# A change to a kernel

A Trainium2 kernel in raw Bass. Each change is traced through the code before it is run; then its result is given, and at the end why.

## The inputs

From the reference program:

~~~python
kernel_name = 'mk_metaformer_d2_conv_nchw128_r4_c515b0'
~~~

The reference program's inputs, by name, type and shape:

~~~text
x: float32 [4, 32, 28, 28]
L0_conv_w_shift1: float32 [32, 32, 1, 1]
L0_conv_w_add1: float32 [32, 32, 1, 1]
L0_conv_bn1_gamma: float32 [32]
L0_conv_bn1_beta: float32 [32]
L0_conv_bn1_mean: float32 [32]
L0_conv_bn1_var: float32 [32]
L0_conv_w_shift2: float32 [32, 32, 3, 3]
L0_conv_w_add2: float32 [32, 32, 3, 3]
L0_conv_bn2_gamma: float32 [32]
L0_conv_bn2_beta: float32 [32]
L0_conv_bn2_mean: float32 [32]
L0_conv_bn2_var: float32 [32]
L0_ffn_ffn_w1: float32 [33, 19, 32, 128]
L0_ffn_ffn_b1: float32 [33, 19, 128]
L0_ffn_ffn_w2: float32 [33, 19, 128, 32]
L0_ffn_ffn_b2: float32 [33, 19, 32]
L0_ffn_wq: float32 [33, 19, 32, 32]
L0_ffn_wk: float32 [33, 19, 32, 32]
L0_ffn_wv: float32 [33, 19, 32, 32]
L0_ffn_wo: float32 [33, 19, 32, 32]
L0_ffn_attn_mask: bool [33, 19]
L0_ffn_ffn_mask: bool [33, 19]
L1_conv_w1: float32 [32, 32, 3, 3]
L1_conv_b1: float32 [32]
L1_conv_w2: float32 [32, 32, 3, 3]
L1_conv_b2: float32 [32]
L1_conv_s_in: float32 [1]
L1_conv_s_a1: float32 [1]
L1_conv_s_a2: float32 [1]
L1_ffn_sigma: float32 [16]
L1_ffn_phi: float32 [1024, 16]
L1_ffn_M_u: float32 [4, 3, 32, 32]
L1_ffn_M_phi_plus: float32 [4, 16, 32, 32]
L1_ffn_M_phi_minus: float32 [4, 16, 32, 32]
L1_ffn_log_weights: float32 [4]
L1_ffn_gumbel: float32 [4]
~~~

## The kernel

This version passes the check below. Parts that the changes do not touch are left out, as marked.

~~~python
from contextlib import ExitStack
import concourse.bass as bass
from concourse import mybir
F32 = mybir.dt.float32
BF16 = mybir.dt.bfloat16
I32 = mybir.dt.int32
U32 = mybir.dt.uint32
U8 = mybir.dt.uint8
ALU = mybir.AluOpType
ACT = mybir.ActivationFunctionType
AX = mybir.AxisListType
ds = bass.ds
P = 128
NIMG, C, SIDE = 4, 32, 28
T = SIDE * SIDE
QU = T // 4
HT = T // 2
# ... lines 18 to 23 stand in the diff
OPW = 1024
QT, NQ = 112, 7
NK = 16
NPH = T // 2
# ... lines 28 to 35 left out
PC = dict(g=0, be=2, mu=4, va=6, cb=8, sc=10, lw=13, gu=17, sg=21, n=25)
_c, CC = 0, {}
for _n, _w in (("bones", 128), ("vsel", 32), ("spread", 512), ("eps5", 1), ("eps6", 1), ("head", 0), ("ident", 128), ("nident", 128), ("sel1", 256), ("sel2", 256), ("corr", 128),
               ("perm", 128), ("zero", 128), ("ones", 128), ("dsel", 128), ("dmask", 1),
               ("iota", 4), ("blk4", NB), ("opw", NOPS)):
    CC[_n] = _c
    _c += _w
CC["n"] = _c
def on_scalar(c8, cg=0):
    return c8 in (1, 4, 6)
RG = 5
CQ = 8
NG = CQ + 9 * CQ
ON_ACT = [on_scalar(g % CQ) for g in range(NG)]
ACT_UPTO = [sum(ON_ACT[:g]) for g in range(NG + 1)]
DVE_UPTO = [g - a for g, a in enumerate(ACT_UPTO)]
# ... lines 52 to 68 left out
def build(nc, x, par, con, ws1, wa1c, wa1r, ws2, wa2c, wa2r, amt, fmt, fwa, fwb, aw,
          cw1, cw2, phe, pho, mpp, mpm, mu, out):
    with ExitStack() as ctx:
        def sb(name, shape, dt=F32):
            return ctx.enter_context(nc.sbuf_tensor(name, shape, dt))
        def sem(name):
            return ctx.enter_context(nc.semaphore(name))
        PS = ctx.enter_context(nc.psum_tensor("PS", [P, 8, 512], F32))
        X = sb("X", [P, T]); XN = sb("XN", [P, T])
        TMP = sb("TMP", [P, NIMG * PS_ * PS_])
        XC, SQ, SD, RS = (TMP[:, n * T:n * T + T] for n in range(4))
        SDC = sb("SDC", [P, QU]); RSC = sb("RSC", [P, QU]); Y1 = sb("Y1", [P, T])
        H1P = sb("H1P", [P, PADF]); S2P = sb("S2P", [P, PADF])
        Y2R = TMP[:, :].rearrange("p (b t) -> p b t", b=NIMG)
        X1 = sb("X1", [P, T]); HSUM = sb("H", [P, PS_ * SIDE]); H = HSUM[:, 0:T]
        pool_ = sb("pool_", [P, 2 * NQ * T + NK * (NPH + 1)])
        RING = pool_[:, 0:RG * NIMG * T].rearrange("p (n b t) -> p n b t", n=RG, b=NIMG)
        arena = pool_[:, 0:2 * NQ * T]
        HO = pool_[:, 2 * NQ * T:].rearrange("p (k t) -> p k t", k=NK)
        HIDT = arena[:, 0:4 * T].rearrange("p (n t) -> p n t", n=8)
        UEV = arena[:, 0:4 * T].rearrange("p (n t) -> p n t", n=8)
        HE = sb("HE", [P, NK, NPH])
        QZ = sb("QZ", [P, 4, T])
# ... lines 92 to 97 stand in the diff
        AMT = sb("AMT", [P, NOPS * NB], U8); FMT = sb("FMT", [P, NOPS * NB], U8)
        AMF = HSUM[:, 0:NOPS * NB]; KEYT = sb("KEYT", [P, NOPS * NB])
        LOOK = sb("LOOK", [P, NOPS * NB]); NEXT = sb("NEXT", [P, NOPS]); CAND = sb("CAND", [P, NOPS]); MX8 = sb("MX8", [P, 8])
        KMAX = sb("KMAX", [P, 1]); PREV = sb("PREV", [P, 1])
        KINT = sb("KINT", [P, 1], I32); PINT = sb("PINT", [P, 1], I32)
        W1R = sb("W1R", [P, HID + 1]); W2S = sb("W2S", [P, C + 1])
        B2C = sb("B2C", [P, 1])
        B1S = W2S[:, C:C + 1]; B2S = W1R[:, HID:HID + 1]
        W4R = sb("W4R", [P, 4, C])
        VT = sb("VT", [P, NIMG, NQ * C])
        TOPS = sb("TOPS", [P, NQ, NIMG]); REST = sb("REST", [P, NQ, NIMG])
        MB = sb("MB", [P, NQ, P], BF16); MROW = sb("MROW", [P, T], BF16)
        IDB = sb("IDB", [P, QT], BF16); MINUS = sb("MINUS", [P, QT], BF16)
        CEN = sb("CEN", [P, P])
        XS9 = Y1
# ... lines 113 to 116 left out
        RISE = arena[:, 0:2 * NIMG * HT].rearrange("p (n b t) -> p n b t", n=2, b=NIMG)
        APART = arena[:, 8 * HT:9 * HT]
        ACC = arena[:, PR * NIMG * QC[0]:(PR + 1) * NIMG * QC[0]].rearrange("p (b t) -> p b t", b=NIMG)
        CW1 = sb("CW1", [P, 9 * P]); CW2 = sb("CW2", [P, 9 * P])
        CQ1 = sb("CQ1", [P, 9 * P], BF16); CQ2 = sb("CQ2", [P, 9 * P], BF16)
# ... lines 122 to 124 left out
        NMG = sb("NMG", [P, 1])
        WMX = sb("WMX", [P, 2]); WRW = sb("WRW", [P, 2]); QS = sb("QS", [P, 24])
        MPP = sb("MPP", [P, 4, P]); MPM = sb("MPM", [P, 4, P]); MSC = sb("MSC", [P, 4, P])
        ASEG = sb("ASEG", [P, 2, 4, P]); MUR = sb("MUR", [P, 4, 96]); MUS = sb("MUS", [P, 4, 96])
        MUL = sb("MUL", [P, 4, C]); ULAG = QZ
        WSM = sb("WSM", [P, 48]); WIX = sb("WIX", [P, 8], U32)
        UPZ = CW1[:, 0:2 + 1024]
        URV = CW2[:, 0:1024]
        def con_(name, w=None, rows=P):
            a = CC[name]
            return CON[0:rows, a:a + (w or P)]
        def par_(name, i=0, w=1):
            return PAR[:, PC[name] + i:PC[name] + i + w]
        def half(ap, h):
# ... lines 139 to 144 stand in the diff
        def bank(b, w=HT, rows_=slice(0, P)):
            return PS[rows_, b, 0:w]
        def window(tap):
            v = Y2R.rearrange("p b (r c) -> p b r c", r=PS_)
            return v[:, :, tap // 3:tap // 3 + SIDE, tap % 3:tap % 3 + SIDE]
        def inner(b0, h, n=2):
            v = Y2R.rearrange("p b (r c) -> p b r c", r=PS_)
            return v[:, b0:b0 + n, 1 + h * HROWS:1 + h * HROWS + HROWS, 1:1 + SIDE]
        def grid(ap):
            return ap.rearrange("p (a b) -> p a b", b=SIDE)
        SEL = {True: con_("sel1", 256).rearrange("p (c m) -> p c m", c=CQ),
               False: con_("sel2", 256).rearrange("p (c m) -> p c m", c=CQ)}
# ... lines 157 to 163 stand in the diff
            "key_chain key_ready row_done decided "
            "ffn_wa ffn_wb att_w ffn_h1 hid_act hid_dve ffn_out ffn_h bias_kept att_proj keys_done q_done v_proj v_done "
            "sc_rise sc_done rise_out top_go st_done top_step top_split top_rows row_act row_dve exp_done acc_done den_done pv_done num_out den_out att_scaled att_wo att_h "
# ... lines 167 to 172 left out
        def _(sp):
            sp.dma_start(half(X, 0), half(x, 0)).then_inc(s["x_in"], 16)
            for q, rows_ in by_image(par, PC["n"], 0, PC["cb"]):
                sp.dma_start(PAR[q, 0:PC["cb"]], rows_).then_inc(s["par_in"], 16)
            sp.dma_start(PAR[:, PC["cb"]:], par[:, PC["cb"]:]).then_inc(s["par_in"], 16)
            sp.dma_start(WS1N, bass.AP(ws1.tensor, 0, [[C * P + C, NIMG], [P, C], [1, C]])).then_inc(s["wa1_in"], 16)
            sp.dma_start(WA1[:, :], bass.AP(wa1c.tensor, 0, [[CQ, 4], [C, C], [1, CQ]])).then_inc(s["wa1_in"], 16)
            for b in range(NIMG):
                for g in range(4):
                    sp.dma_start(WS2N[32 * b + 8 * g:32 * b + 8 * g + 8, :, :],
                                 bass.AP(ws2.tensor, (32 * g + 8 * b) * 9 * P + C * b, [[9 * P, 8], [P, 9], [1, C]])).then_inc(s["ws2_in"], 16)
            for q, rows_ in by_image(con, CC["n"], CC["dmask"], 1):
                sp.dma_start(DMK[q, :], rows_).then_inc(s["sum_in"], 16)
# ... lines 186 to 198 stand in the diff
            chosen = sp.alloc_register("sp_chosen")
            def fetch():
                sp.load(raw, KINT[0:1, 0:1], bass_reorder=False)
# ... lines 202 to 218 left out
            def step(c):
                n = sp.snap(chosen, min_val=1, max_val=NB)
                sp.wait_ge(s["decided"], n + 1)
                sp.sem_inc(s["sp_woke"], 1)
# ... lines 223 to 233 left out
        def _(g):
            hd = CC["head"]
            g.dma_start(CON[:, 0:QU], con[:, 0:QU]).then_inc(s["con_mean"], 16)
            g.dma_start(CON[:, QU:hd], con[:, QU:hd]).then_inc(s["con_head"], 16)
# ... lines 238 to 249 stand in the diff
                g.dma_start(MUR[32 * b:32 * b + 32, :, :], mu).then_inc(s["mst_in"], 16)
            g.dma_start(CW1[:, :], cw1).then_inc(s["cw_in"], 16)
            g.dma_start(CW2[:, :], cw2).then_inc(s["cw_in"], 16)
            g.wait_ge(s["ws2_in"], 256)
            for tap in range(9):
                g.tensor_copy(WS2[:, tap, :].rearrange("p (n m) -> p n m", n=4),
                              WS2N[:, tap, :].unsqueeze(1).to_broadcast([P, 4, C])).then_inc(s["ws_rep"], 1)
            g.memset(MB[:, :, :], 0.0).then_inc(s["zeroed"], 1)
# ... lines 258 to 269 stand in the diff
            g.memset(URV, 0.0).then_inc(s["zeroed"], 1)
        @block.scalar
        def _(a):
            def norm(k, eps):
                for h in range(2):
                    if k == 0:
                        a.wait_ge(s["ln_cent"], h + 1)
                    else:
# ... lines 278 to 284 stand in the diff
            norm(0, "eps6")
            a.wait_ge(s["par_in"], 80)
            a.activation(BN[:, 0:2], par_("va", 0, 2), ACT.Sqrt, bias=con_("eps5", 1)).then_inc(s["bn_sd"], 1)
            a.activation(WSM[:, 36:40], par_("sg", 0, 4), ACT.Sqrt).then_inc(s["sg_ready"], 1)
            a.wait_ge(s["sg_ready"], 1)
            a.activation(WSM[:, 40:44], WSM[:, 36:40], ACT.Sqrt).then_inc(s["sg_ready"], 1)
            a.wait_ge(s["w_chain"], 2)
            a.activation(WSM[:, 8:12], WSM[:, 4:8], ACT.Exp, accum_out=WSM[:, 12:13]).then_inc(s["wexp"], 1)
            a.activation(WSM[:, 44:45], con_("eps6", 1), ACT.Sqrt)
            for h in range(2):
                a.wait_ge(s["c1_done"], h + 1)
                a.activation(Y1R[:, 0:2, h * HT:h * HT + HT], PS[:, 4 - 4 * h:6 - 4 * h, 0:HT], ACT.Copy).then_inc(s["y1_ready"], 1)
            a.wait_ge(s["y1_ready"], 2)
            a.wait_ge(s["y1_dve"], 2)
            a.wait_ge(s["wa1_in"], 32)
            for g in range(CQ):
                if ON_ACT[g]:
                    if g >= RG:
# ... lines 303 to 312 stand in the diff
            a.wait_ge(s["c2_done"], 1)
# ... lines 314 to 320 stand in the diff
                if n == CQ:
                    for h in range(2):
                        a.wait_ge(s["s2_done"], h + 1)
                        a.activation(rows(S2P, h, 1, 1), grid(bank(4 + h)), ACT.Copy).then_inc(s["s2_ready"], 1)
                if n == 52:
                    a.wait_ge(s["u_mixed"], 4)
                    for lag in range(3):
                        q = slice(32 * lag, 32 * lag + 32)
                        a.activation(MUL[q, :, :], MUS[q, :, C * lag:C * lag + C], ACT.Copy).then_inc(s["d_ready"], 1)
                if n in (63, 66):
                    i = (n - 63) // 3
                    a.wait_ge(s["cq_chain"], 2 * i + 2)
                    a.activation((CQ1, CQ2)[i][:, :], (CW1, CW2)[i][:, :], ACT.Identity, bias=NMG[:, 0:1]).then_inc(s["cq_done"], 1)
                if ON_ACT[g]:
# ... lines 335 to 342 stand in the diff
            code = a.alloc_register("a_code"); na = a.alloc_register("a_na"); nf = a.alloc_register("a_nf")
            a.load(code, KINT[0:1, 0:1], bass_reorder=False)
            a.reg_mov(code, a.snap(code) & (OPW - 1))
# ... lines 346 to 348 left out
            def step(c):
                with a.If((c & 1) > 0):
                    k = a.snap(na, min_val=0, max_val=NB)
                    for h in range(2):
                        a.wait_ge(s["att_proj"], k * 4 + (h + 3))
                        a.activation(half(QT_, h), bank(h), ACT.Copy).then_inc(s["q_done"], 1)
                    a.activation(WSM[:, 44:45], con_("eps6", 1), ACT.Exp)
                    for j in range(NQ):
                        for p in range(2):
# ... lines 358 to 360 left out
                            a.activation(RISE[0:QT, j % 2, 2 * p:2 * p + 2, :], PS[0:QT, 4 + 2 * p:6 + 2 * p, 0:HT],
                                         ACT.Relu).then_inc(s["rise_out"], 1)
                    a.wait_ge(s["v_proj"], k + 1)
                    a.activation(VT[0:QT, :, :], PS[0:QT, 4:8, 0:C * NQ], ACT.Copy).then_inc(s["v_done"], 1)
                    a.wait_ge(s["top_rows"], k * 2 + 1)
                    a.activation(MROW[:, 0:QC[0]], bank(6, QC[0]), ACT.Copy).then_inc(s["row_act"], 1)
                    def sums_out(ch):
                        a.wait_ge(s["pv_done"], k * 14 + (NQ * ch + NQ))
                        a.activation(NUM[:, Q0[ch]:Q0[ch] + QC[ch]], bank(6, QC[ch]), ACT.Copy).then_inc(s["num_out"], 1)
                    for st in range(2 * NQ):
                        ch = st // NQ
                        for pair in range(2):
                            u = 2 * st + pair
# ... lines 374 to 379 left out
                            a.activation(PT[0:QT, st % PR, 2 * pair:2 * pair + 2, 0:QC[ch]],
                                         PS[0:QT, 2 * (u % 3):2 * (u % 3) + 2, 0:QC[ch]], ACT.Exp, scale=SCALE).then_inc(s["exp_done"], 1)
# ... lines 382 to 385 left out
                    a.activation(H[:, 0:QC[0]], bank(0, QC[0]), ACT.Copy).then_inc(s["att_h"], 1)
                    a.reg_add(na, na, 1)
                with a.If((c & 2) > 0):
# ... lines 389 to 392 left out
                    for u in range(0, 8, 2):
                        a.wait_ge(s["ffn_h1"], k * 8 + (u + 1))
                        a.activation(HIDT[:, u, :], bank(u), ACT.Relu, bias=B1S).then_inc(s["hid_act"], 1)
                    a.wait_ge(s["bias_kept"], k + 1)
                    for h in range(2):
                        a.wait_ge(s["ffn_out"], k * 2 + (h + 1))
                        a.activation(half(H, h), bank(h), ACT.Identity, bias=B2C[:, :]).then_inc(s["ffn_h"], 1)
# ... lines 400 to 406 left out
            a.activation(WSM[:, 44:45], con_("eps6", 1), ACT.Sqrt)
            norm(2, "eps6")
            for i in range(2):
                for h in range(2):
                    a.wait_ge(s["cc_done"], 2 * i + h + 1)
                    a.activation(half(SQ, h), bank(4 + h), ACT.Relu, bias=QS[:, 10 + i:11 + i],
# ... lines 413 to 415 left out
            a.activation(UT[:, 0:4, :], PS[:, 4, 0:512].rearrange("p (i m) -> p i m", i=4), ACT.Copy).then_inc(s["ut_act"], 1)
            a.wait_ge(s["zeroed"], 5)
            a.wait_ge(s["ln_out"], 8)
            a.activation(UPZ[:, 2:2 + T], URV[:, 1023:1023 - T:-1], ACT.Copy).then_inc(s["u_plain"], 1)
            for u in range(0, 64, 2):
# ... lines 421 to 423 left out
                a.activation(UEV[:, u % 8, :], bank(u % 6), ACT.Copy).then_inc(s["uev_act"], 1)
        @block.vector
        def _(v):
            nln = 0
            nb = 1
            def bl(ins):
                nonlocal nb
# ... lines 431 to 448 stand in the diff
                        v.wait_ge(s["ln_mean"], h + 1)
                        v.tensor_tensor(half(XC, h), half(src, h), bank(h), ALU.subtract).then_inc(s["ln_cent"], 1)
                    else:
                        v.wait_ge(s["ln_sq"], 2 * k + h + 1)
                        v.tensor_copy(half(XC, h), bank(h)).then_inc(s["ln_cent"], 1)
# ... lines 454 to 460 stand in the diff
                    v.wait_ge(s["ln_bc"], 2 * k + h + 1)
                    v.tensor_tensor(dst(h), half(XC, h), bank(h), ALU.mult).then_inc(s["ln_out"], 1)
            nw = 0
# ... lines 464 to 468 left out
            def gates():
                v.wait_ge(s["par_in"], 80)
                wl(v.tensor_tensor(WSM[:, 0:4], par_("lw", 0, 4), par_("gu", 0, 4), ALU.add))
                v.tensor_reduce(WSM[:, 13:14], WSM[:, 0:4], AX.X, ALU.max).then_inc(s["bn_chain"], 1)
                v.wait_ge(s["bn_chain"], 1)
                wl(v.tensor_scalar(WSM[:, 4:8], WSM[:, 0:4], WSM[:, 13:14], None, ALU.subtract))
            v.memset(XC[:, 0:QU], 0.0).then_inc(s["idle_src"], 1)
            v.memset(NMG[:, :], -MAGIC)
            v.memset(WSM[:, 16:24], -1.0).then_inc(s["w_fill"], 1)
            v.wait_ge(s["x_in"], 16)
            v.wait_ge(s["x_low_in"], 16)
            norm(0, X, lambda h: half(XN, h), gates)
            for h in range(2):
                v.wait_ge(s["c1_done"], h + 1)
                v.tensor_copy(Y1R[:, 2:4, h * HT:h * HT + HT], PS[:, 6 - 4 * h:8 - 4 * h, 0:HT]).then_inc(s["y1_dve"], 1)
            v.wait_ge(s["y1_ready"], 2)
            v.wait_ge(s["y1_dve"], 2)
            v.wait_ge(s["wa1_in"], 32)
            for g in range(CQ):
# ... lines 488 to 496 stand in the diff
            b4 = con_("blk4", NB, 1).unsqueeze(1).to_broadcast([1, NOPS, NB])
            kt = KEYT[0:1, :].rearrange("p (o b) -> p o b", o=NOPS)
            lk = LOOK[0:1, :].rearrange("p (o b) -> p o b", o=NOPS)
            def look_ahead():
                v.tensor_tensor(lk, b4, PREV[0:1, :].unsqueeze(2).to_broadcast([1, NOPS, NB]), ALU.is_lt)
                v.drain()
                v.tensor_tensor(lk, lk, kt, ALU.mult)
                v.drain()
                v.tensor_reduce(NEXT[0:1, :], lk, AX.X, ALU.max)
                v.drain()
                v.tensor_tensor(NEXT[0:1, :], NEXT[0:1, :], con_("opw", NOPS, 1), ALU.add)
# ... lines 508 to 515 left out
            v.wait_ge(s["con_in"], 16)
            wl(v.reciprocal(WSM[:, 14:15], WSM[:, 12:13]))
            wl(v.tensor_scalar(WSM[:, 16:20], WSM[:, 8:12], WSM[:, 14:15], None, ALU.mult))
# ... lines 519 to 521 left out
            wl(v.tensor_scalar(WSM[:, 28:32], con_("iota", 4), WSM[:, 15:16], None, ALU.is_equal))
            wl(v.tensor_tensor(WSM[:, 32:36], WSM[:, 28:32], WSM[:, 16:20], ALU.subtract))
            v.tensor_tensor(WSM[:, 24:28], WSM[:, 32:36], WSM[:, 16:20], ALU.add).then_inc(s["w_soft"], 1)
# ... lines 525 to 530 left out
            def widest():
                v.wait_ge(s["wmx_rows"], 1)
                v.tensor_reduce(WRW[0:1, :], PS[0:1, 0, 0:256].rearrange("p (a b) -> p a b", a=2), AX.X, ALU.max).then_inc(s["wmx_row"], 1)
            def scales():
                v.wait_ge(s["wmx_bc"], 1)
                ql(v.tensor_scalar(QS[:, 0:2], PS[:, 1, 0:2], 1.0 / 127.0, None, ALU.mult))
                v.reciprocal(QS[:, 2:4], QS[:, 0:2]).then_inc(s["q_sc"], 1)
# ... lines 538 to 544 left out
            def box(step):
                if step == 0:
                    v.wait_ge(s["s2_ready"], 2)
                    v.tensor_tensor(hs, y2[:, :, 0:SIDE], y2[:, :, 1:1 + SIDE], ALU.add).then_inc(s["xs9_chain"], 1)
                else:
                    v.wait_ge(s["xs9_chain"], step)
                if step == 1:
                    v.tensor_tensor(hs, hs, y2[:, :, 2:2 + SIDE], ALU.add).then_inc(s["xs9_chain"], 1)
                if step == 2:
                    v.tensor_tensor(xs, hs[:, 0:SIDE, :], hs[:, 1:1 + SIDE, :], ALU.add).then_inc(s["xs9_chain"], 1)
                if step == 3:
                    v.tensor_tensor(xs, xs, hs[:, 2:2 + SIDE, :], ALU.add).then_inc(s["xs9_ready"], 1)
# ... lines 557 to 561 left out
            def mixers(par_i, step):
                v.wait_ge(s["d_chain"], nd)
                if step == 0:
                    v.wait_ge(s["mst_in"], 16 * 6)
# ... lines 566 to 571 left out
                if step == 2:
                    dl(v.tensor_scalar(ASEG[:, par_i, 0, :], MSC[:, 0, :], WSM[:, 24:25], None, ALU.mult))
                if step > 2:
                    i = step - 2
                    dl(v.scalar_tensor_tensor(ASEG[:, par_i, i, :], MSC[:, i, :], WSM[:, 24 + i:25 + i], ASEG[:, par_i, i - 1, :],
                                              ALU.mult, ALU.add))
            def u_mixers(i):
                v.wait_ge(s["u_mixed"], i)
                if i == 0:
                    v.tensor_scalar(MUS[:, 0, :], MUR[:, 0, :], WSM[:, 24:25], None, ALU.mult).then_inc(s["u_mixed"], 1)
                else:
                    v.scalar_tensor_tensor(MUS[:, i, :], MUR[:, i, :], WSM[:, 24 + i:25 + i], MUS[:, i - 1, :],
                                           ALU.mult, ALU.add).then_inc(s["u_mixed"], 1)
            def quantised(i, step):
                src = (CW1, CW2)[i]
                if step == 0:
                    v.wait_ge(s["q_sc"], 1)
                    v.tensor_scalar(src[:, :], src[:, :], QS[:, 2 + i:3 + i], -128.0, ALU.mult, ALU.max).then_inc(s["cq_chain"], 1)
                if step == 1:
                    v.wait_ge(s["cq_chain"], 2 * i + 1)
                    v.tensor_scalar(src[:, :], src[:, :], 127.0, MAGIC, ALU.min, ALU.add).then_inc(s["cq_chain"], 1)
            def biases():
                ql(v.tensor_scalar(QS[:, 14:16], QS[:, 14:16], -2.0 ** 31, 2.0 ** 31, ALU.max, ALU.min))
                ql(v.tensor_scalar(QS[:, 16:18], QS[:, 14:16], MAGIC, -MAGIC, ALU.add, ALU.add))
                ql(v.tensor_tensor(QS[:, 18:20], QS[:, 14:16], QS[:, 14:16], ALU.mult))
                ql(v.tensor_scalar(QS[:, 18:20], QS[:, 18:20], 2.0 ** 44, None, ALU.is_lt))
                ql(v.tensor_tensor(QS[:, 16:18], QS[:, 16:18], QS[:, 14:16], ALU.subtract))
                ql(v.tensor_tensor(QS[:, 16:18], QS[:, 16:18], QS[:, 18:20], ALU.mult))
                ql(v.tensor_tensor(QS[:, 16:18], QS[:, 16:18], QS[:, 14:16], ALU.add))
                ql(v.tensor_tensor(QS[:, 10:12], QS[:, 16:18], QS[:, 8:10], ALU.mult))
            v.wait_ge(s["mask_in"], 32)
# ... lines 603 to 606 left out
                ins.then_inc(s["key_chain"], 1)
                v.wait_ge(s["key_chain"], nk)
            for step in range(6):
                mixers(0, step)
# ... lines 611 to 619 stand in the diff
                if n == 20:
                    widest()
                if n == 32:
# ... lines 623 to 635 left out
                if n in (50, 52):
                    quantised(0, (n - 50) // 2)
                if n in (54, 56):
# ... lines 639 to 646 stand in the diff
            kl(v.tensor_tensor(af, af, b4, ALU.mult))
            v.tensor_tensor(kt, kt, af, ALU.add).then_inc(s["key_ready"], 1)
            v.memset(PREV[0:1, :], 1e6).then_inc(s["key_ready"], 1)
            v.wait_ge(s["key_ready"], 2)
            look_ahead()
            for h in range(2):
                v.wait_ge(s["h2_ready"], h + 1)
                v.tensor_tensor(half(XC, h), half(SQ, h), half(XN, h), ALU.add).then_inc(s["x1_tmp"], 1)
                v.wait_ge(s["x1_tmp"], h + 1)
                v.scalar_tensor_tensor(half(X1, h), half(XC, h), 0.0, half(X, h), ALU.max, ALU.add).then_inc(s["x1_ready"], 1)
            v.wait_ge(s["x1_ready"], 2)
            norm(1, X1, lambda h: half(H, h))
            def decide(count):
                v.wait_ge(s["row_done"], count)
                row = PS[0:1, 6, 0:NOPS]
                v.tensor_reduce(KMAX[0:1, :], row, AX.X, ALU.max)
                v.drain()
                v.scalar_tensor_tensor(CAND[0:1, :], row, KMAX[0:1, :], NEXT[0:1, :], ALU.is_equal, ALU.mult)
                v.drain()
                v.tensor_reduce(KMAX[0:1, :], CAND[0:1, :], AX.X, ALU.max)
# ... lines 667 to 669 left out
            def residual():
                v.tensor_tensor(X[:, :], X1[:, :], H[:, :], ALU.add).then_inc(s["x2_ready"], 1)
# ... lines 672 to 681 left out
            def step(c):
                past()
                look_ahead()
                with v.If((c & 1) > 0):
                    k = v.snap(na, min_val=0, max_val=NB)
                    v.wait_ge(s["att_proj"], k * 4 + 1)
                    v.tensor_copy(half(KEYS, 0), bank(2)).then_inc(s["keys_done"], 1)
                    v.drain()
                    v.wait_ge(s["att_proj"], k * 4 + 2)
                    v.tensor_tensor(APART, bank(3), half(KEYS, 0), ALU.subtract).then_inc(s["keys_done"], 1)
                    v.tensor_copy(half(KEYS, 1), bank(3)).then_inc(s["keys_done"], 1)
                    for j in range(NQ):
                        for b in range(NIMG):
# ... lines 695 to 698 left out
                            v.tensor_tensor_reduce(RISE[0:QT, j % 2, b, :], PS[0:QT, b, 0:HT], RISE[0:QT, j % 2, b, :], 1.0, -3.4e38,
                                                   ALU.add, ALU.max, TOPS[0:QT, j, b:b + 1]).then_inc(s["top_step"], 1)
# ... lines 701 to 711 left out
                    def added(ch, i):
# ... lines 713 to 716 left out
                        v.tensor_tensor(ACC[0:QT, :, 0:w], PT[0:QT, (st - 1) % PR, :, 0:w] if i == 1 else ACC[0:QT, :, 0:w],
                                        PT[0:QT, st % PR, :, 0:w], ALU.add).then_inc(s["acc_done"], 1)
# ... lines 719 to 727 left out
                    v.tensor_tensor(NUM[:, 0:QC[0]], NUM[:, 0:QC[0]], DEN[:, 0:QC[0]], ALU.mult).then_inc(s["att_scaled"], 1)
# ... lines 729 to 734 left out
                    v.tensor_tensor(H[:, QC[0]:T], DEN[:, QC[0]:T], bank(1, QC[1]), ALU.mult).then_inc(s["att_h"], 1)
                    v.reg_add(na, na, 1)
                with v.If((c & 2) > 0):
# ... lines 738 to 741 left out
                    for u in range(1, 8, 2):
                        v.wait_ge(s["ffn_h1"], k * 8 + (u + 1))
                        v.tensor_scalar(HIDT[:, u, :], bank(u), B1S, 0.0, ALU.add, ALU.max).then_inc(s["hid_dve"], 1)
# ... lines 745 to 754 left out
            def hold(src, recip, low, high, tmp):
                ql(v.tensor_scalar(tmp, src, recip, low, ALU.mult, ALU.max))
                ql(v.tensor_scalar(tmp, tmp, high, MAGIC, ALU.min, ALU.add))
            v.wait_ge(s["pads"], 7)
            for h in range(2):
                v.wait_ge(s["ln_out"], 4 + h + 1)
                hold(half(XN, h), QS[:, 4:5], -128.0, 127.0, half(SD, h))
                v.tensor_scalar(rows(XQP, h, 1, 1), grid(half(SD, h)), -MAGIC, None, ALU.add).then_inc(s["q_xin"], 1)
            for h in range(2):
                v.wait_ge(s["cv_relu"], h + 1)
                hold(half(SQ, h), QS[:, 5:6], 0.0, 255.0, half(XC, h))
                v.tensor_scalar(rows(HQP, h, 1, 1), grid(half(XC, h)), -MAGIC, None, ALU.add).then_inc(s["cv_q"], 1)
            for h in range(2):
                v.wait_ge(s["cv_relu"], 2 + h + 1)
                hold(half(SQ, h), QS[:, 6:7], 0.0, 255.0, half(SD, h))
                v.tensor_scalar(half(RS, h), half(SD, h), -MAGIC, par_("sc", 2), ALU.add, ALU.mult).then_inc(s["x3_ready"], 1)
            def summed():
                v.wait_ge(s["x3_ready"], 2)
                v.tensor_tensor(X1[:, :], X[:, :], RS[:, :], ALU.add).then_inc(s["x3_sum"], 1)
            v.wait_ge(s["zeroed"], 5)
            norm(3, X1, lambda h: URV[:, 1023 - h * HT:1023 - (h + 1) * HT:-1], None, summed)
            v.wait_ge(s["ut_done"], 2)
            v.tensor_copy(UT[:, 4:8, :], PS[:, 5, 0:512].rearrange("p (i m) -> p i m", i=4)).then_inc(s["ut_dve"], 1)
# ... lines 778 to 785 left out
            for a2 in range(2):
                v.wait_ge(s["mix_done"], 14 + 2 * a2)
                v.tensor_tensor(y[:, :, a2], x3[:, :, a2], bank(6 + a2), ALU.add).then_inc(s["y_ready"], 1)
        @block.tensor
        def _(t):
            def mm(out_, lhsT, rhs, start=True, stop=True):
                return t.matmul(out_, lhsT, rhs, start=start, stop=stop, skip_group_check=True)
            def keep_warm(n, src=CON, b=3):
                for _ in range(n):
# ... lines 795 to 807 stand in the diff
                    if ready:
                        t.wait_ge(s[ready], h + 1)
                    if summed:
                        last = mm(bank(h), CEN[:, :], half(summed, h), False, True)
                    else:
                        last = mm(bank(h), CEN[:, :] if k else con_("bones"), half(src, h))
                    last.then_inc(s["ln_mean"], 1)
# ... lines 815 to 828 stand in the diff
            norm(0, X)
            t.wait_ge(s["ws_rep"], 1)
            for h in range(2):
                t.wait_ge(s["ln_out"], h + 1)
                for b in range(NIMG):
                    q = slice(32 * b, 32 * b + 32)
# ... lines 835 to 845 stand in the diff
            keep_warm(WARM["evictions"], b=6)
            t.wait_ge(s["y1_ready"], 2)
            t.wait_ge(s["y1_dve"], 2)
# ... lines 849 to 873 stand in the diff
                    t.wait_ge(s["wmx_part"], 2)
                    for i in range(2):
                        last = mm(PS[0:1, 0, 128 * i:128 * i + 128], WMX[:, i:i + 1], con_("ident"))
                    last.then_inc(s["wmx_rows"], 1)
# ... lines 878 to 888 stand in the diff
            def token_row():
                mm(PS[0:1, 6, 0:32], H[:, 0:1], con_("ident", 32)).then_inc(s["row_done"], 1)
                keep_warm(WARM["choice"])
# ... lines 892 to 899 left out
            def step(c):
                keep_warm(WARM["weights"])
                with t.If((c & 1) > 0):
# ... lines 903 to 908 left out
                    for i in (1, 0):
                        for h in range(2):
                            for b in range(NIMG):
                                q = slice(32 * b, 32 * b + 32)
                                last = mm(bank(2 * i + h, HT, q), W4R[q, i, :], half(H, h)[q])
                            last.then_inc(s["att_proj"], 1)
                    def against(j, b, h):
                        q = slice(32 * b, 32 * b + 32)
                        return mm(PS[0:QT, 4 - 4 * h + b, 0:HT], QT_[q, QT * j:QT * j + QT], half(KEYS, 0)[q] if h else APART[q, :])
# ... lines 918 to 1012 left out
                with t.If((c & 2) > 0):
# ... lines 1014 to 1016 left out
                    for h in range(2):
                        for b in range(NIMG):
                            q = slice(32 * b, 32 * b + 32)
                            mm(bank(4 * h + b), W1R[q, 0:HID], half(H, h)[q]).then_inc(s["ffn_h1"], 1)
# ... lines 1021 to 1041 left out
            for i, (w, src) in enumerate(((CQ1, XQP), (CQ2, HQP))):
                for h in range(2):
                    for tap in range(9):
                        if h == 0 and tap in (0, 6):
                            t.wait_ge(s["cv_q" if i else "q_xin"], tap // 6 + 1)
# ... lines 1047 to 1070 left out
            t.wait_ge(s["strip_in"], 32)
# ... lines 1072 to 1111 left out
def _constants():
    import numpy as np
    con = np.zeros((P, CC["n"]), np.float32)
# ... lines 1115 to 1204 left out
~~~

## The check

Each version is built for the chip and then run in the instruction-level simulator with its race detector on. The run must end, and the outputs must be finite and agree with the reference within bounds. A version can fail by a data race, a semaphore race, a deadlock, NaN or inf, wrong values, a read of memory that it has not written, or a refusal by the build. The simulator fills memory that was never written with NaN and refuses most reads of bytes that still belong to an earlier tile.

## Change 1, to the kernel above

~~~diff
--- before.py
+++ after.py
@@ -18,6 +18,7 @@
 HROWS = SIDE // 2
 PS_ = SIDE + 2
 PADF = 904
+EI = 98
 NB, NOPS, HID = 33, 19, 128
 STEPS = (4, 8)
 WARM = dict(inputs=6, means=4, squares=2, deviations=4, choice=8, weights=8, exponentials=2, sums=2, copies=11, evictions=3, shifts=4, relus=4, values=1, projections=2)
@@ -92,6 +93,7 @@
         Y1R = QZ
         PAR = sb("PAR", [P, PC["n"]]); CON = sb("CON", [P, CC["n"]])
         WS1 = sb("WS1", [P, P]); DMK = sb("DMK", [P, 1]); CORRN = sb("CORRN", [P, C])
+        VSEL2 = sb("VSEL2", [P, 2, C]); SPR2 = sb("SPR2", [P, 512])
         WA1 = sb("WA1", [P, CQ]); WA1R = sb("WA1R", [P, C])
         WS2 = sb("WS2", [P, 9, P]); WA2 = sb("WA2", [P, 9 * CQ]); WA2R = sb("WA2R", [P, 9 * C])
         BN = sb("BN", [P, 24])
@@ -139,6 +141,8 @@
             return ap[:, h * HT:(h + 1) * HT]
         def quarter(ap, q):
             return ap[:, q * QU:(q + 1) * QU]
+        def eighth(ap, e):
+            return ap[:, e * EI:(e + 1) * EI]
         def rows(ap, h, dh=0, dw=0):
             v = ap[:, 0:PS_ * PS_].rearrange("p (a b) -> p a b", a=PS_)
             return v[:, h * HROWS + dh:h * HROWS + dh + HROWS, dw:dw + SIDE]
@@ -157,7 +161,7 @@
         def by_image(src, n, c0=0, w=None):
             return [(slice(32 * b, 32 * b + 32), bass.AP(src.tensor, c0 + 8 * n * b, [[32 * n, 4], [n, 8], [1, w or n]])) for b in range(NIMG)]
         s = {n: sem(n) for n in (
-            "sp_woke idle_src corr_in ws_rep x_low_in x_in par_in con_in wa1_in w_a_in sum_in mask_in ws2_in cw_in strip_in mst_in "
+            "sp_woke idle_src corr_in wa2r_in first_half vsel_made spread_in ws_rep x_low_in x_in par_in con_in wa1_in w_a_in sum_in mask_in ws2_in cw_in strip_in mst_in "
             "cen_ready ln_mean ln_cent ln_sq ln_var ln_sd ln_rs ln_bc ln_out con_mean con_head "
             "bn_sd bn_ready bn_chain pads zeroed c1_done y1_ready y1_dve ring_free dve_unit act_unit adder_done "
             "h1_ready c2_done y2_ready s2_done s2_ready xs9_ready xs9_chain h2_ready x1_tmp x1_ready "
@@ -186,13 +190,14 @@
             for q, rows_ in by_image(wa1r, C):
                 sp.dma_start(WA1R[q, :], rows_).then_inc(s["sum_in"], 16)
             for q, rows_ in by_image(wa2r, 9 * C):
-                sp.dma_start(WA2R[q, :], rows_).then_inc(s["sum_in"], 16)
+                sp.dma_start(WA2R[q, :], rows_).then_inc(s["wa2r_in"], 16)
             for q in range(4):
                 sp.dma_start(WA2[32 * q:32 * q + 32, :], bass.AP(wa2c.tensor, CQ * q, [[9 * C, C], [C, 9], [1, CQ]])).then_inc(s["w_a_in"], 16)
+            sp.dma_start(SPR2[4:P, :], con[0:P - 4, CC["spread"]:CC["spread"] + 512]).then_inc(s["spread_in"], 16)
             sp.dma_start(AMT[0:1, :], amt).then_inc(s["mask_in"], 16)
             sp.dma_start(FMT[0:1, :], fmt).then_inc(s["mask_in"], 16)
             sp.dma_start(HE[:, :, :], bass.AP(phe.tensor, 0, [[1, P], [LE, NK], [1, NPH]])).then_inc(s["strip_in"], 16)
-            sp.wait_ge(s["adder_done"], 2)
+            sp.wait_ge(s["ring_free"], NG)
             sp.dma_start(HO[:, :, :], bass.AP(pho.tensor, 0, [[1, P], [LO, NK], [1, NPH + 1]])).then_inc(s["strip_in"], 16)
             code = sp.alloc_register("sp_code"); which = sp.alloc_register("sp_which")
             raw = sp.alloc_register("sp_raw")
@@ -238,12 +243,15 @@
             g.dma_start(CON[:, hd:], con[:, hd:]).then_inc(s["con_in"], 16)
             g.memset(H1P[:, :], 0.0).then_inc(s["pads"], 1)
             g.memset(S2P[:, :], 0.0).then_inc(s["pads"], 1)
+            g.memset(SPR2[0:4, :], 0.0).then_inc(s["spread_in"], 1)
+            g.memset(VSEL2[:, :, :], 0.0).then_inc(s["vsel_made"], 1)
             g.wait_ge(s["wa1_in"], 32)
             g.tensor_copy(WS1[:, :].rearrange("p (n m) -> p n m", n=4),
                           WS1N.unsqueeze(1).to_broadcast([P, 4, C])).then_inc(s["ws_rep"], 1)
             g.wait_ge(s["con_in"], 16)
-            g.tensor_copy(CORRN[0:C, :].rearrange("p (a c) -> p a c", a=4),
-                          con_("corr").rearrange("p (a b c) -> p a b c", a=4, b=NIMG)[0:C, :, 0, :]).then_inc(s["corr_in"], 1)
+            pair = con_("corr").rearrange("p (a b c) -> p a b c", a=4, b=NIMG)[0:2 * C]
+            g.tensor_tensor(CORRN[0:2 * C, :].rearrange("p (a c) -> p a c", a=4),
+                            pair[:, :, 0, :], pair[:, :, 1, :], ALU.add).then_inc(s["corr_in"], 1)
             g.dma_start(MPP[:, :, :], mpp).then_inc(s["mst_in"], 16)
             g.dma_start(MPM[:, :, :], mpm).then_inc(s["mst_in"], 16)
             for b in range(NIMG):
@@ -258,12 +266,16 @@
             g.memset(B2C[:, :], 0.0).then_inc(s["ffn_h"], 1)
             g.memset(MINUS[:, :], -1.0).then_inc(s["zeroed"], 1)
             g.tensor_copy(IDB[:, :], con_("ident", QT)).then_inc(s["zeroed"], 1)
+            g.wait_ge(s["vsel_made"], 1)
+            for e in range(2):
+                g.tensor_copy(VSEL2[:, e, :].rearrange("p (b j) -> p b j", b=NIMG)[:, :, 4 * e:4 * e + 4],
+                              con_("vsel", C).rearrange("p (b j) -> p b j", b=NIMG)[:, :, 4 * e:4 * e + 4]).then_inc(s["vsel_made"], 1)
             g.tensor_tensor(CEN[:, :], con_("ident"), con_("bones"), ALU.subtract).then_inc(s["cen_ready"], 1)
             g.wait_ge(s["ln_out"], 2)
             edge = Y2R.rearrange("p b (r c) -> p b r c", r=PS_)
             for e in (edge[:, :, 0, :], edge[:, :, PS_ - 1, :], edge[:, :, 1:1 + SIDE, 0], edge[:, :, 1:1 + SIDE, PS_ - 1]):
                 g.memset(e, 0.0).then_inc(s["pads"], 1)
-            g.wait_ge(s["adder_done"], 2)
+            g.wait_ge(s["ring_free"], NG)
             g.memset(H1P[:, :], 0.0).then_inc(s["pads"], 1)
             g.wait_ge(s["cq_done"], 2)
             g.memset(UPZ, 0.0).then_inc(s["zeroed"], 1)
@@ -278,7 +290,8 @@
                         a.wait_ge(s["ln_mean"], 2 * k + h + 1)
                     a.activation(half(SQ, h), half(XC, h) if k == 0 else bank(h), ACT.Square).then_inc(s["ln_sq"], 1)
                 a.wait_ge(s["ln_var"], k + 1)
-                a.activation(SDC[:, :], bank(2, QU), ACT.Sqrt, bias=con_(eps, 1)).then_inc(s["ln_sd"], 1)
+                w = EI if k else QU
+                a.activation(SDC[:, 0:w], bank(2, w), ACT.Sqrt, bias=con_(eps, 1)).then_inc(s["ln_sd"], 1)
             a.dma_start(half(X, 1), half(x, 1)).then_inc(s["x_low_in"], 16)
             a.wait_ge(s["con_head"], 16)
             a.activation(WSM[:, 44:45], con_("eps6", 1), ACT.Sqrt)
@@ -303,10 +316,12 @@
                         a.wait_ge(s["ring_free"], g - RG + 1)
                     a.activation(RING[:, g % RG, :, :], Y1R[:, :, :], ACT.Abs, bias=WA1[:, g:g + 1],
                                  scale=-1.0).then_inc(s["act_unit"], 1)
-            a.wait_ge(s["adder_done"], 1)
             a.wait_ge(s["bn_ready"], 1)
             a.wait_ge(s["pads"], 1)
             for h in range(2):
+                a.wait_ge(s["adder_done"], 4 if h == 0 else 7)
+                if h:
+                    a.wait_ge(s["ring_free"], CQ)
                 a.activation(rows(H1P, h, 1, 1), grid(bank(6 + h)), ACT.Relu, bias=BN[:, 10:11],
                              scale=BN[:, 8:9]).then_inc(s["h1_ready"], 1)
             a.wait_ge(s["pads"], 6)
@@ -314,7 +329,9 @@
             for c in range(2):
                 a.activation(inner(0, 0, 4)[64 * c:64 * c + 64], PS[0:64, 0:4, 0:HT].rearrange("p b (r c) -> p b r c", r=HROWS),
                              ACT.Copy).then_inc(s["y2_ready"], 1)
-            a.wait_ge(s["y2_ready"], 4)
+            a.activation(inner(0, 1, 4)[64:P, :, HROWS - 2:HROWS, :], PS[64:P, 0:4, HT - 2 * SIDE:HT].rearrange("p b (r c) -> p b r c", r=2),
+                         ACT.Copy).then_inc(s["y2_ready"], 1)
+            a.wait_ge(s["y2_ready"], 5)
             a.wait_ge(s["w_a_in"], 64)
             for n in range(9 * CQ):
                 g = CQ + n
@@ -335,8 +352,11 @@
                     a.wait_ge(s["ring_free"], g - RG + 1)
                     a.activation(RING[:, g % RG, :, :].rearrange("p b (r c) -> p b r c", r=SIDE), window(n // CQ), ACT.Abs,
                                  bias=WA2[:, n:n + 1], scale=-1.0).then_inc(s["act_unit"], 1)
-            a.wait_ge(s["adder_done"], 2)
+            a.wait_ge(s["bn_ready"], 2)
             for h in range(2):
+                a.wait_ge(s["adder_done"], 11 if h == 0 else 14)
+                if h:
+                    a.wait_ge(s["ring_free"], NG)
                 a.activation(half(SQ, h), bank(6 + h), ACT.Relu, bias=BN[:, 11:12], scale=BN[:, 9:10]).then_inc(s["h2_ready"], 1)
             norm(1, "eps5")
             a.wait_ge(s["decided"], 1)
@@ -431,18 +451,22 @@
                 nb += 1
                 ins.then_inc(s["bn_chain"], 1)
                 v.wait_ge(s["bn_chain"], nb)
-            def batch_norms():
-                v.wait_ge(s["sum_in"], 16 * 12)
-                v.tensor_reduce(BN[:, 2:3], WA1R[:, :], AX.X, ALU.add)
-                bl(v.tensor_reduce(BN[:, 3:4], WA2R[:, :], AX.X, ALU.add))
-                v.wait_ge(s["bn_sd"], 1)
-                bl(v.reciprocal(BN[:, 4:6], BN[:, 0:2]))
-                bl(v.tensor_tensor(BN[:, 6:8], BN[:, 4:6], par_("g", 0, 2), ALU.mult))
-                v.tensor_scalar(BN[:, 8:10], BN[:, 6:8], -1.0, None, ALU.mult)
-                v.wait_ge(s["con_in"], 16)
-                bl(v.scalar_tensor_tensor(BN[:, 12:14], BN[:, 2:4], DMK[:, 0:1], par_("mu", 0, 2), ALU.mult, ALU.subtract))
-                bl(v.tensor_tensor(BN[:, 14:16], BN[:, 12:14], BN[:, 6:8], ALU.mult))
-                v.tensor_tensor(BN[:, 10:12], BN[:, 14:16], par_("be", 0, 2), ALU.add).then_inc(s["bn_ready"], 1)
+            def batch_norm(i):
+                if i == 0:
+                    v.wait_ge(s["sum_in"], 16 * 8)
+                    bl(v.tensor_reduce(BN[:, 2:3], WA1R[:, :], AX.X, ALU.add))
+                else:
+                    v.wait_ge(s["wa2r_in"], 16 * 4)
+                    bl(v.tensor_reduce(BN[:, 3:4], WA2R[:, :], AX.X, ALU.add))
+                if i == 0:
+                    v.wait_ge(s["bn_sd"], 1)
+                    bl(v.reciprocal(BN[:, 4:6], BN[:, 0:2]))
+                    bl(v.tensor_tensor(BN[:, 6:8], BN[:, 4:6], par_("g", 0, 2), ALU.mult))
+                    v.tensor_scalar(BN[:, 8:10], BN[:, 6:8], -1.0, None, ALU.mult)
+                    v.wait_ge(s["con_in"], 16)
+                bl(v.scalar_tensor_tensor(BN[:, 12 + i:13 + i], BN[:, 2 + i:3 + i], DMK[:, 0:1], par_("mu", i), ALU.mult, ALU.subtract))
+                bl(v.tensor_tensor(BN[:, 14 + i:15 + i], BN[:, 12 + i:13 + i], BN[:, 6 + i:7 + i], ALU.mult))
+                v.tensor_tensor(BN[:, 10 + i:11 + i], BN[:, 14 + i:15 + i], par_("be", i), ALU.add).then_inc(s["bn_ready"], 1)
             def norm(k, src, dst, between=None, after=None):
                 for h in range(2):
                     if k == 0:
@@ -454,7 +478,8 @@
                 if between:
                     between()
                 v.wait_ge(s["ln_sd"], k + 1)
-                v.reciprocal(RSC[:, :], SDC[:, :]).then_inc(s["ln_rs"], 1)
+                w = EI if k else QU
+                v.reciprocal(RSC[:, 0:w], SDC[:, 0:w]).then_inc(s["ln_rs"], 1)
                 if after:
                     after()
                 for h in range(2):
@@ -488,9 +513,15 @@
                 if not ON_ACT[g]:
                     if g >= RG:
                         v.wait_ge(s["ring_free"], g - RG + 1)
-                    v.tensor_scalar(RING[:, g % RG, :, :], Y1R[:, :, :], WA1[:, g:g + 1], None,
-                                    ALU.max).then_inc(s["dve_unit"], 1)
-            batch_norms()
+                    if g == 0:
+                        for h in range(2):
+                            v.tensor_scalar(RING[:, 0, :, h * HT:h * HT + HT], Y1R[:, :, h * HT:h * HT + HT], WA1[:, 0:1], None,
+                                            ALU.max).then_inc(s["dve_unit" if h else "first_half"], 1)
+                    else:
+                        v.tensor_scalar(RING[:, g % RG, :, :], Y1R[:, :, :], WA1[:, g:g + 1], None,
+                                        ALU.max).then_inc(s["dve_unit"], 1)
+            batch_norm(0)
+            batch_norm(1)
             v.wait_ge(s["cw_in"], 32)
             v.tensor_reduce(WMX[:, 0:1], CW1[:, :], AX.X, ALU.max, apply_absolute_value=True).then_inc(s["wmx_part"], 1)
             v.tensor_reduce(WMX[:, 1:2], CW2[:, :], AX.X, ALU.max, apply_absolute_value=True).then_inc(s["wmx_part"], 1)
@@ -611,9 +642,10 @@
             v.wait_ge(s["pads"], 6)
             v.wait_ge(s["c2_done"], 1)
             for c in range(2):
-                v.tensor_copy(inner(0, 1, 4)[64 * c:64 * c + 64],
-                              PS[64:128, 0:4, 0:HT].rearrange("p b (r c) -> p b r c", r=HROWS)).then_inc(s["y2_ready"], 1)
-            v.wait_ge(s["y2_ready"], 4)
+                r = HROWS - 2 * c
+                v.tensor_copy(inner(0, 1, 4)[64 * c:64 * c + 64, :, 0:r, :],
+                              PS[64:128, 0:4, 0:r * SIDE].rearrange("p b (r c) -> p b r c", r=r)).then_inc(s["y2_ready"], 1)
+            v.wait_ge(s["y2_ready"], 5)
             v.wait_ge(s["w_a_in"], 64)
             for n in range(9 * CQ):
                 g = CQ + n
@@ -639,8 +671,14 @@
                     quantised(1, (n - 54) // 2)
                 if not ON_ACT[g]:
                     v.wait_ge(s["ring_free"], g - RG + 1)
-                    v.tensor_scalar(RING[:, g % RG, :, :].rearrange("p b (r c) -> p b r c", r=SIDE), window(n // CQ),
-                                    WA2[:, n:n + 1], None, ALU.max).then_inc(s["dve_unit"], 1)
+                    unit = RING[:, g % RG, :, :].rearrange("p b (r c) -> p b r c", r=SIDE)
+                    if n == 0:
+                        for h in range(2):
+                            r = slice(h * HROWS, h * HROWS + HROWS)
+                            v.tensor_scalar(unit[:, :, r, :], window(0)[:, :, r, :], WA2[:, 0:1], None,
+                                            ALU.max).then_inc(s["dve_unit" if h else "first_half"], 1)
+                    else:
+                        v.tensor_scalar(unit, window(n // CQ), WA2[:, n:n + 1], None, ALU.max).then_inc(s["dve_unit"], 1)
             kl(v.scalar_tensor_tensor(KEYT[0:1, :], KEYT[0:1, :], 2.0, AMF[0:1, :], ALU.mult, ALU.add))
             kl(v.tensor_scalar(AMF[0:1, :], KEYT[0:1, :], 0.0, None, ALU.is_gt))
             af = AMF[0:1, :].rearrange("p (o b) -> p o b", o=NOPS)
@@ -795,13 +833,21 @@
                     mm(bank(b, QU), src[:, 0:P], src[:, 0:QU])
             def bridge(b=3):
                 mm(bank(b, 1), con_("ident"), CON[:, 0:1])
-            def spread(h, to):
+            def spread(k, h, to):
+                if k:
+                    for e in range(4):
+                        q = 2 * h + e // 2
+                        by = SPR2[:, :] if e % 2 else con_("spread", 512)
+                        last = mm(PS[:, to + h, EI * e:EI * e + EI], by[:, P * q:P * q + P], RSC[:, 0:EI])
+                    return last
                 for q in (2 * h, 2 * h + 1):
                     last = mm(PS[:, to + h, QU * (q % 2):QU * (q % 2) + QU], con_("spread", 512)[:, P * q:P * q + P], RSC[:, :])
                 return last
             def norm(k, src, ready=None, summed=None):
                 if k == 1:
                     t.wait_ge(s["cen_ready"], 1)
+                    t.wait_ge(s["vsel_made"], 3)
+                    t.wait_ge(s["spread_in"], 17)
                 for h in range(2):
                     if k == 0:
                         t.wait_ge(s["x_low_in" if h else "x_in"], 16)
@@ -815,14 +861,18 @@
                 keep_warm(WARM["squares" if k else "means"])
                 for q in range(4):
                     t.wait_ge(s["ln_sq"], 2 * k + q // 2 + 1)
-                    last = mm(PS[32 * q:32 * q + 32, 2, 0:QU], con_("vsel", C), quarter(SQ, q))
+                    if k:
+                        for e in range(2):
+                            last = mm(PS[32 * q:32 * q + 32, 2, 0:EI], VSEL2[:, e, :], eighth(SQ, 2 * q + e), e == 0, e == 1)
+                    else:
+                        last = mm(PS[32 * q:32 * q + 32, 2, 0:QU], con_("vsel", C), quarter(SQ, q))
                 last.then_inc(s["ln_var"], 1)
                 keep_warm(WARM["deviations"])
                 if k == 0:
                     t.wait_ge(s["con_head"], 16)
                 t.wait_ge(s["ln_rs"], k + 1)
                 for h in range(2):
-                    spread(h, 0).then_inc(s["ln_bc"], 1)
+                    spread(k, h, 0).then_inc(s["ln_bc"], 1)
             t.wait_ge(s["idle_src"], 1)
             keep_warm(WARM["inputs"], XC)
             t.wait_ge(s["con_mean"], 16)
@@ -835,11 +885,19 @@
                     last = mm(bank(4 - 4 * h + b), WS1[q, :], half(XN, h)[q, :])
                 last.then_inc(s["c1_done"], 1)
             def group(g, fresh=False):
-                t.wait_ge(s["dve_unit"], DVE_UPTO[g + 1])
+                first, final = g in (0, CQ), g in (CQ - 1, NG - 1)
+                if first:
+                    t.wait_ge(s["first_half"], 1 + g // CQ)
+                else:
+                    t.wait_ge(s["dve_unit"], DVE_UPTO[g + 1])
                 t.wait_ge(s["act_unit"], ACT_UPTO[g + 1])
                 for h in range(2):
+                    if first and h:
+                        t.wait_ge(s["dve_unit"], DVE_UPTO[g + 1])
                     for b in range(NIMG):
                         last = mm(PS[32 * b:32 * b + 32, 6 + h, 0:HT], SEL[ON_ACT[g]][:, g % CQ, :], half(RING[:, g % RG, b, :], h), fresh, False)
+                        if final and 4 * h + b < 7:
+                            last.then_inc(s["adder_done"], 1)
                 last.then_inc(s["ring_free"], 1)
             t.wait_ge(s["con_in"], 16)
             t.wait_ge(s["y1_dve"], 1)
@@ -849,25 +907,25 @@
             t.wait_ge(s["corr_in"], 1)
             for h in range(2):
                 for b in range(NIMG):
-                    mm(PS[32 * b:32 * b + 32, 6 + h, 0:HT], CORRN[0:C, :], half(Y1R[0:C, b, :], h), True, False)
+                    mm(PS[32 * b:32 * b + 32, 6 + h, 0:HT], CORRN[C * h:C * h + C, :], half(Y1R[C * h:C * h + C, b, :], h), True, False)
             for g in range(CQ):
                 group(g)
-            mm(PS[0:1, 5, 500:501], CON[:, 0:1], CON[:, 0:1]).then_inc(s["adder_done"], 1)
             keep_warm(WARM["shifts"], b=5)
             t.wait_ge(s["ws_rep"], 10)
-            t.wait_ge(s["h1_ready"], 2)
             for tap in range(9):
                 for h in range(2):
+                    if tap == 0:
+                        t.wait_ge(s["h1_ready"], h + 1)
                     for b in range(NIMG):
                         q = slice(32 * b, 32 * b + 32)
                         last = mm(grid(bank(b, HT, slice(64 * h, 64 * h + 64))), WS2[q, tap, 0:64],
                                   rows(H1P, h, tap // 3, tap % 3)[q], tap == 0, tap == 8)
             last.then_inc(s["c2_done"], 1)
             keep_warm(WARM["copies"], b=7)
-            t.wait_ge(s["y2_ready"], 4)
+            t.wait_ge(s["y2_ready"], 5)
             for h in range(2):
                 for b in range(NIMG):
-                    last = mm(grid(PS[32 * b:32 * b + 32, 4 + h, 0:HT]), CORRN[0:C, :], inner(b, h, 1)[0:C, 0, :, :])
+                    last = mm(grid(PS[32 * b:32 * b + 32, 4 + h, 0:HT]), CORRN[C * h:C * h + C, :], inner(b, h, 1)[C * h:C * h + C, 0, :, :])
                 last.then_inc(s["s2_done"], 1)
             for n in range(9 * CQ):
                 if n == 8:
@@ -878,11 +936,11 @@
                 if n == 26:
                     t.wait_ge(s["wmx_row"], 1)
                     mm(PS[:, 1, 0:2], con_("ones", P, 1), WRW[0:1, :]).then_inc(s["wmx_bc"], 1)
+                if n == 9 * CQ - 1:
+                    t.wait_ge(s["xs9_ready"], 1)
+                    for h in range(2):
+                        mm(bank(6 + h), con_("ident"), half(XS9, h), False, False)
                 group(CQ + n, n == 0)
-            t.wait_ge(s["xs9_ready"], 1)
-            for h in range(2):
-                last = mm(bank(6 + h), con_("ident"), half(XS9, h), False, False)
-            last.then_inc(s["adder_done"], 1)
             keep_warm(WARM["relus"])
             norm(1, X1, "x1_ready")
             t.wait_ge(s["ln_out"], 3)
~~~

### Trace

1. The hunks, in order.
- `EI = 98`.
- New SBUF tensors `VSEL2` (256 B per partition) and `SPR2` (2048 B).
- Helper `eighth`.
- New semaphores `wa2r_in first_half vsel_made spread_in`.
- SP: WA2R loads move to `wa2r_in`, a shifted load goes to SPR2, and the HO load waits on `ring_free`.
- GpSimd: SPR2 and VSEL2 are filled, CORRN grows to 64 rows, and the H1P memset waits on `ring_free`.
- ACT: SDC width is 98 for k>0, `adder_done` waits become 4/7 and 11/14, and a third Y2 copy reads PS[64:P, 0:4].
- DVE: `batch_norm(i)`, RSC width, first units in halves, second Y2 copy shortened to 12 rows.
- PE: `spread(k, h, to)`, variance by eighths, `group` with first/final, CORRN row tiles 0 and 32, per-half `h1_ready`, XS9 matmuls moved before the last group.

2. Space. The new tensors add 2304 B. Some lines are left out (lines 52 to 68, 113 to 116, 122 to 124), and no total is formed here.

3. `wa2r_in` and `sum_in`. The old wait was 16 * 12: four DMK, four WA1R, four WA2R loads. Now `sum_in` gets 8 * 16 and `wa2r_in` 4 * 16; `batch_norm` waits on exactly those. `bn_chain` starts at 1 through `gates`, and each `bl` adds one and waits for it. BN columns 12, 14, 10 for i=0 and 13, 15, 11 for i=1 are disjoint. ACT waits `bn_ready` 1 before BN[:, 10:11] and 2 before BN[:, 11:12]. Closed.

4. Does `first_half` match? `on_scalar(0)` is false, so g=0 and g=8 belong to DVE. At g=0 the lower half increments `first_half` to 1 and the upper half `dve_unit` to 1; at n=0 `first_half` becomes 2. PE waits `1 + g // CQ`, 1 then 2, and before h=1 waits `DVE_UPTO[g + 1]`. Slot 0 and slot 3 (8 % 5) are read only in the half written. Middle group 40 keeps the old waits. Closed.

5. `adder_done`. For g=7 the matmuls with 4h+b < 7 increment: 4 after bank 6, 7 after three of bank 7, and the eighth increments `ring_free` to 8. ACT waits 4, then 7 and `ring_free` 8. For g=79 the counts are 11, 14 and `ring_free` 80 = NG. PE may write bank 7 while ACT reads bank 6, which are different banks. SQ lies in TMP under Y2R: at 11, PE has passed its waits for every `dve_unit` and `act_unit` and the XS9 matmuls, so Y2R's window readers are done. Closed.

6. XS9 before group 79: both matmuls use start False on banks 6 and 7, after group 8 opened them. Bank completion is then carried by group 79's increments, since the Trainium skill's tensor-engine page says matmuls complete in program order. `xs9_ready` comes from `box(3)`, whose call is left out; DVE needs `ring_free` of 75 at most for unit 79, and PE already gives 79 before this wait. No cycle shows, even from a call anywhere in the loop.

7. The HO load and H1P memset after `ring_free` 80: RING spans 15680 elements and HO starts at 10976, so the load must follow every RING read; 80 is the last matmul's increment. Closed.

8. CORRN. Rows 0:64 are the sum of the b=0 and b=1 columns of `corr`. Rows 32:64 repeat rows 0:32 only if `corr` is block diagonal by image; `_constants` is left out. Both operands start at partition 0 or at 32, and row tile 0 writes bank 6 (or 4), row tile 32 bank 7 (or 5), so two row tiles never meet in a bank. WS1 and WS2 are replicated over four column blocks, so partitions 32:64 hold the same channels. Legal.

9. VSEL2 is memset (1), then copied after `wait_ge(s["vsel_made"], 1)` to 3; PE waits 3. Does its `vsel` source have a wait? Columns 128 to 160 arrive through the `con_mean` DMA on the GpSimd queue, and GpSimd waits only `con_in`. CEN reads `bones` from that same DMA at the next instruction, also without such a wait. This is a weak spot in both versions; how the detector orders DMAs of one queue is not printed, so the step stays open but adds no new kind of access.

10. SPR2: memset 0:4 adds 1, the DMA into 4:P adds 16, PE waits 17. Only both together reach 17, so the wait has one meaning, although the skill asks for a dedicated DMA semaphore. With vsel columns (b j), rows j<4 take eighth 2q and j≥4 eighth 2q+1; a spread with its entry at j=0, shifted by four rows, picks j=4. The constant values are left out. RSC[:, 0:98] is fully written from SDC. Shapes agree: 4 * 98 = 392.

11. conv2: tap 0, h=0 reads padded rows 0 to 13, all from h1 half 0 and the pad; h=1 waits `h1_ready` 2. Banks 0 to 3 are written while ACT reads bank 7. Closed.

12. The Y2 copies. ACT's loop reads `PS[0:64, 0:4, 0:HT]` twice, quadrants 0 and 1. DVE reads `PS[64:128, 0:4, 0:r * SIDE]` with r=14, then 12, quadrants 2 and 3. In the kernel before the change the two engines never share a quadrant. The added ACT copy reads `PS[64:P, 0:4, HT - 2 * SIDE:HT]`: columns 336 to 391 of banks 0 to 3, quadrants 2 and 3. Its SBUF output, rows 12 and 13 of partitions 64:P, is disjoint from DVE's rows 0 to 11, so the Y2R count of 5 (ACT 3, DVE 2) is right. Is there an order between ACT's third read and DVE's two reads?

13. Both engines wait only `c2_done` 1. Neither waits on `y2_ready` until after its own copies; the wait for 5 follows ACT's third copy. Nothing orders them. Sizes: ACT's first two move 4 * 392 = 1568 elements each at 1.2 GHz, roughly 2.9 µs together with fixed cost; DVE moves 1568 then 1344 at 0.96 GHz from PSUM, 3.0 µs plus fixed cost. ACT's third copy therefore starts near the end of DVE's second, and a delay of DVE moves it further in.

14. Do reads against reads matter? The Trainium skill's PSUM page says yes: ScalarE and VectorE reads on one bank × 32-partition quadrant raise `PSUM_COLLISION`, disjoint columns included. The kernel respects this: in `norm` for k>0 DVE's `tensor_copy(half(XC, h), bank(h))` waits `ln_sq` 2k+h+1, which is ACT's Square of the same bank; no data dependency between these two reads asks for that wait. The printed FFN and UT evictions split by bank. The third copy alone breaks the pattern.

15. Forecast. Counts, ring halves and accumulation order close. Open but unshown are the values of `corr` and `spread`. The first fault met is at `c2_done`: ACT's added read of PS[64:P] in banks 0 to 3, unordered with DVE's reads of the same banks and quadrants, a PSUM bank conflict. The remaining doubt is whether the detector counts two reads.

Verdict before the run: it fails with a data race (chance of passing: 30 in 100).

### Result

The version failed with a data race.

~~~text
PsumBankConflict: PSUM bank conflict (core 0): Activation READ(PS) and the earlier DVE READ(PS) both use PSUM bank 0, partitions 64-95, and nothing orders them: the earlier instruction is DVE instruction #51 and engine Activation is only synchronized with DVE instructions through #26.
Prior Instruction I-1865 : DVE TensorCopy out=[dt.float32@TMP_set+230851:[[3600, 64], [900, 4], [30, 12], [1, 28]]] in=[dt.float32@PS_set+262144:[[4096, 64], [512, 4], [1, 336]]]  update:S[y2_ready]++1
Current Instruction I-509 : ACT Activation out=[dt.float32@TMP_set+231211:[[3600, 64], [900, 4], [30, 2], [1, 28]]] in=[dt.float32@PS_set+262480:[[4096, 64], [512, 4], [1, 56]], 0, 1, 0] func=ActivationFunctionType.Copy  update:S[y2_ready]++1
~~~

## Trying a fix

Steps 12 to 14 found it: Activation I-509 is the added 56-column read of PS[64:P], DVE I-1865 the 336-column copy. Activation's order reaches only DVE #26, not #51. The third copy must wait for both DVE copies; `y2_ready` at 4 proves them done.

~~~diff
--- before.py
+++ after.py
@@ -330,4 +330,5 @@
                 a.activation(inner(0, 0, 4)[64 * c:64 * c + 64], PS[0:64, 0:4, 0:HT].rearrange("p b (r c) -> p b r c", r=HROWS),
                              ACT.Copy).then_inc(s["y2_ready"], 1)
+            a.wait_ge(s["y2_ready"], 4)
             a.activation(inner(0, 1, 4)[64:P, :, HROWS - 2:HROWS, :], PS[64:P, 0:4, HT - 2 * SIDE:HT].rearrange("p b (r c) -> p b r c", r=2),
                          ACT.Copy).then_inc(s["y2_ready"], 1)
~~~

Before the third copy only two ACT and two DVE copies can raise `y2_ready`, so 4 requires all four. The third increment follows that wait and gives 5. DVE waits for 5 only after its own copies, so no cycle arises and no space is added. The remaining risk is a later fault that the first one hid: the mixed increments of `spread_in`, the `vsel` read, or the unprinted values of `corr` and `spread`. Chance of passing: 85 in 100.

The patched version passed the check.

The run confirms that waiting for `y2_ready` 4 orders ACT's third read after both DVE copies, and the check finds no later fault; the patched version was not run on a chip. The patch cures the fault. It gives up the overlap of that third copy with DVE's second, but keeps the shortened DVE copy and the rest of the change. Splitting the copies by bank at the same lines would be another way to mend it.

## Why change 1 failed

The rule that decides is on the Trainium skill's PSUM page: two engines may not access one bank × 32-partition quadrant at once, reads against reads and disjoint columns included. In the kernel before the change ACT kept to `PS[0:64]` and DVE to `PS[64:128]`, so quadrants separated them and no wait was needed.

On a chip, overlapping reads would raise `PSUM_COLLISION` and mostly return wrong data, by that page; whether these copies overlap in time is not run.

The trace in hindsight. The forecast was right, and steps 12 to 14 decided it. Step 13 says that both engines wait only for `c2_done`; both also wait for `pads` 6, which puts no order between their copies. The result settles the doubt of step 15 whether two reads count. Steps 8 and 10 rested on the left-out `_constants`, step 6 on the left-out call of `box`, and step 9 left the `vsel` source open. The patched version keeps those lines and passes, so the checker accepts them; for the `vsel` copy without a wait on `con_mean`, that settles nothing about a chip.

To carry over. When a change moves part of one engine's PSUM eviction to another engine, compare the bank × 32-partition quadrants that both engines read or write, not the columns. Where they share one, look for a wait that orders the two accesses, or split them by bank or by quadrant.
